# Audio transformer: tokenizer, multi-head attention, and a routed feed-forward layer

A Trainium2 kernel in raw Bass, and a series of changes to it. Each change is traced through the code, then its result is given.

The kernel runs three stages, `tokenize`, `attend` and `feed_forward`, each a software pipeline over blocks in which every engine has its own program and semaphores alone order the engines. In `attend`, body i of each engine works on several blocks at once: Pool and SP prepare and transpose blocks ahead, PE forms maxima for blocks i + 1 and i + 2 and scores for block i, and later steps finish blocks i - 1 to i - 3. PE writes scores into `p_s` and `p_s5`, row maxima products into `p_ma` and `p_mb`, and shares `p_z` between the qkv product and the output projection. ACT turns scores into `probs` and copies `p_z` out, DVE reduces the maxima and adds the residual, and SP issues every transposing DMA. `kt` has four slots and `qt`, `qm` and `probs` have two, so counts such as `pe_s0[3]` and `pe_mb[1]` tell SP when a slot may be overwritten.

## The inputs

The reference program's inputs, by name, type and shape:

~~~text
x: float32 [128, 256, 192]
L0_tok_W_w: float32 [192, 192]
L0_tok_W_b: float32 [192]
L0_tok_b: float32 [192]
L0_tok_V_w: float32 [1, 192]
L0_tok_V_b: float32 [1]
L0_tok_P_w: float32 [192, 192]
L0_tok_P_b: float32 [192]
L0_attn_w_qkv: float32 [576, 192]
L0_attn_w_proj: float32 [192, 192]
L0_attn_b_proj: float32 [192]
L0_ffn_router_w: float32 [192, 4]
L0_ffn_router_b: float32 [4]
L0_ffn_w1: float32 [4, 192, 192]
L0_ffn_b1: float32 [4, 192]
L0_ffn_w2: float32 [4, 192, 192]
L0_ffn_b2: float32 [4, 192]
~~~

## The kernel

This version passes the check below. Parts that the changes do not touch are left out, as marked.

~~~python
import numpy as np
import concourse.bass as bass
from concourse import mybir
from contextlib import ExitStack
F32 = mybir.dt.float32
F16 = mybir.dt.float16
BF16 = mybir.dt.bfloat16
ALU = mybir.AluOpType
ACT = mybir.ActivationFunctionType
AX = mybir.AxisListType
C = 192
CA, CB = 128, 64
NT = 128
NP = 127
NS = 112
S = 256
HEADS, GRP, QUAD = 8, 2, 4
G8 = C // HEADS // 3
SCALE = float(C // HEADS) ** -0.5
EPS = 1e-5
NE = 4
HID = 192
HCH = NE * HID // 128
FAR = 2.0 ** 15
G = 4
SPLITS = (("wqkv", 512), ("wproj", C), ("wrouter", NE), ("w1", NE * HID))
def seen(count):
    return max(count, 0) if isinstance(count, int) else count
def within(x, n):
    return not isinstance(x, int) or 0 <= x < n
class Tensors:
    pass
def tokenize(nc, t, dram, NB):
    NG = NB // G
    with ExitStack() as ctx:
        sb = lambda name, shape, dt=F32: ctx.enter_context(nc.sbuf_tensor(name, shape, dt))
        ps = lambda name, shape, dt=F32: ctx.enter_context(nc.psum_tensor(name, shape, dt))
        sem = lambda name: ctx.enter_context(nc.semaphore(name))
# ... lines 39 to 78 left out
        def loop(eng, body):
            for i in range(-1, 3):
                body(i, i % 2, i // 2)
            pairs = (NG - 5) // 2
            with eng.Fori(0, pairs) as j:
                body(j * 2 + 3, 1, j + 1)
                body(j * 2 + 4, 0, j + 2)
            for i in range(3 + 2 * pairs, NG + 3):
                body(i, i % 2, i // 2)
        @block.sync
        def _(sp):
            xt_d = dram["xt"]
            def load_xt(g, par):
                if within(g, NG):
                    sp.wait_ge(pool_split, seen(g * 4 - 4))
                    for dst, lo, hi in ((xt_a[:, par], 0, CA), (xt_b[0:CB, par], CA, C), (xt_b[CB:128, par], CA, C)):
                        src = xt_d[bass.ds(g, 1), :, lo:hi, :].rearrange("g b c s -> c (g b) s")
                        sp.dma_start(dst, src).then_inc(xt_in[par], 16)
            for dst, src in ((wtf[0][:, :], dram["wt"][0:128, :]), (wtf[1][:, :], dram["wt"][128:256, :]),
                             (btf[CB:128, :], dram["bt"][CB:128, :]), (tokf[CB:128, :], dram["tok"][CB:128, :])):
                sp.dma_start(dst, src).then_inc(tok_loaded, 16)
            load_xt(0, 0)
            for dst, src in ((t.vw[:, :], dram["vw"]), (t.vb[:, :], dram["vb"])):
                sp.dma_start(dst, src).then_inc(row_loaded, 16)
            load_xt(1, 1)
            for name, parts in splits:
                for k, w in enumerate(parts):
                    sp.dma_start(w[:, :], dram[name][128 * k:128 * (k + 1), :]).then_inc(loaded, 16)
            for dst, src in ((bprojf[:, :], dram["bproj"]), (b2f[:, :], dram["b2"]),
                             (t.brouter[:, :], dram["brouter"]), (t.b1[:, :], dram["b1"]),
                             (w2f[:, :, :], dram["w2"].rearrange("(c p) d -> p c d", p=128))):
                sp.dma_start(dst, src).then_inc(loaded, 16)
            def body(i, par, half):
                if not isinstance(i, int) or i >= 0:
                    load_xt(i + 2, par)
            loop(sp, body)
        @block.tensor
        def _(pe):
            pe.wait_ge(tok_made, 4)
            pe.wait_ge(built, 3)
            ahi, alo, both, low = t.wt
            def project(par, k, odd):
                o, cols = pa[k % 2][:, odd, 0:2 * C], slice(odd * 128, (odd + 1) * 128)
                nc.tensor.matmul(o, xa_hi[:, par, k, cols], ahi[:, :], start=True, stop=False)
# ... lines 123 to 126 left out
            def body(i, par, half):
                for k in range(G):
                    n, two = i * G + k, k % 2
                    if within(n, NB):
                        if k % 2 == 0:
                            pe.wait_ge(pool_split, seen(i * 4 + 2 + 2 * (k // 2)))
                        pe.wait_ge(act_z, seen(n - 1))
                        project(par, k, 0)
                    if k == 1 and within(i - 1, NG):
                        pe.wait_ge(dve_score, seen(i * G))
                        nc.tensor.matmul(p_down, t.below[:, :], score[:, 1 - par, :, 0:2],
                                         start=True, stop=True).then_inc(pe_down, 1)
                    if k == 3 and within(i - 1, NG):
                        pe.wait_ge(dve_weight, seen(i))
                        nc.tensor.matmul(p_up, t.above[:, :], weight[:, 1 - par, :, 2:4],
                                         start=True, stop=True).then_inc(pe_up, 1)
                    if within(n, NB):
                        project(par, k, 1).then_inc(pe_a, 1)
                    u = n - 2 * G
                    if within(u, NB):
                        pe.wait_ge(dve_band, seen(u + 1))
                        pe.wait_ge(act_h, seen(u - 1))
                        for odd in range(2):
                            last = nc.tensor.matmul(ph[two][:, 0:C], band[:, two, odd, :], zs[:, par, k, odd, :],
                                                    start=(odd == 0), stop=(odd == 1))
                        last.then_inc(pe_h, 1)
            loop(pe, body)
        @block.scalar
        def _(act):
            def split(i, par, half, k):
                if within(i + 1, NG):
                    two = slice(k // 2 * 2, k // 2 * 2 + 2)
# ... lines 159 to 165 left out
            def body(i, par, half):
                for k in range(G):
                    n, two = i * G + k, k % 2
                    if within(n, NB):
                        act.wait_ge(pe_a, seen(n + 1))
                        act.wait_ge(dve_score, seen(n - 1))
                        nc.scalar.activation(tanhs[:, two, :].rearrange("p (o c) -> p o c", o=2), pa[two][:, :, 0:C], ACT.Tanh).then_inc(act_tanh, 1)
                    split(i, par, half, k)
                    if within(n, NB):
                        act.wait_ge(pe_h, seen(n - 2 * G + 1))
                        nc.scalar.activation(zs[:, par, k, :, :], pa[two][:, :, C:2 * C], ACT.Copy).then_inc(act_z, 1)
                    u = n - 2 * G - 1
                    if within(u, NB):
                        act.wait_ge(pe_h, seen(u + 1))
                        nc.scalar.activation(t.h[:, bass.ds(u * C, C)], ph[1 - two][:, 0:C], ACT.Copy).then_inc(act_h, 1)
                    if k == 1 and within(i - 1, NG):
                        act.wait_ge(dve_shifted, seen(i))
                        nc.scalar.activation(expo[:, :, :], shifted[:, :, :], ACT.Exp).then_inc(act_exp, 1)
            loop(act, body)
        @block.vector
        def _(dve):
# ... lines 187 to 236 left out
            def softmax(i, par, step):
# ... lines 238 to 240 left out
                if step == 0:
# ... lines 242 to 244 left out
                    dve.wait_ge(dve_right, seen(2 * i - 1))
                    nc.vector.tensor_reduce(least[:, :], score[:, par, :, :], AX.X, ALU.max, negate=True).then_inc(dve_right, 1)
                    dve.wait_ge(dve_right, seen(2 * i))
                    nc.vector.tensor_tensor(shifted[:, :, :], score[:, par, :, :],
# ... lines 249 to 261 left out
            def body(i, par, half):
                for k in range(G):
# ... lines 264 to 288 left out
                    if within(u, NB):
                        dve.wait_ge(act_h, seen(u + 1))
                        nc.vector.bn_stats(t.stats[:, bass.ds(u * 6, 6)], t.h[:, bass.ds(u * C, C)]).then_inc(dve_stats, 1)
                    if isinstance(i, int) and 2 <= n < 12:
                        later_weights(n - 2)
# ... lines 294 to 332 left out
            def body(i, par, half):
                for k in range(G):
                    n, two = i * G + k, k % 2
                    u = n - 2 * G + 1
                    if within(u, NB):
                        up, kk = (par, k + 1) if k < G - 1 else (1 - par, 0)
                        if k == G - 1:
                            pool.wait_ge(dve_weight, seen(i))
                        pool.wait_ge(dve_band, seen(u - 1))
                        if k == 1 and within(i, NG):
                            pool.wait_ge(pool_split, seen(i * 4 + 4))
                        if k == 3 and within(i + 1, NG):
                            pool.wait_ge(pool_split, seen(i * 4 + 6))
                        nc.gpsimd.tensor_tensor(diag[:, 1 - two, :, :], t.ident[:, :].unsqueeze(1).broadcast_to([128, 2, 128]),
                                                weight[:, up, kk, 0:2].unsqueeze(2).broadcast_to([128, 2, 128]), ALU.mult)\
                            .then_inc(pool_diag, 1)
                    if k % 2 == 0 and within(u, NB):
                        pool.wait_ge(pool_diag, seen(u + 1))
                    if k == 0:
                        piece(i, par, 3)
                    else:
                        piece(i + 1, 1 - par, k - 1)
            loop(pool, body)
def norm_terms(nc, t, NB, name):
    with ExitStack() as ctx:
        sb = lambda n, shape: ctx.enter_context(nc.sbuf_tensor(name + n, shape, F32))
        step, var_made, root_made = (ctx.enter_context(nc.semaphore(name + n)) for n in ("step", "var_made", "root_made"))
# ... lines 360 to 387 left out
        def _(act):
            act.wait_ge(var_made, 1)
            nc.scalar.activation(root[:, :], var[:, :], ACT.Sqrt).then_inc(root_made, 1)
def attend(nc, t, NB):
    with ExitStack() as ctx:
        sb = lambda name, shape, dt=F32: ctx.enter_context(nc.sbuf_tensor(name, shape, dt))
        ps = lambda name, shape, dt=F32: ctx.enter_context(nc.psum_tensor(name, shape, dt))
        sem = lambda name: ctx.enter_context(nc.semaphore(name))
        U = 4
        NQ, NK = 3 * HEADS, 3 * HEADS
        K0 = NQ * 32
        scaled, moved = sb("scaled", [128, C]), sb("moved", [128, 1])
        hn = sb("hn", [128, C])
        hx = sb("hx", [128, 2, 2 * C], F16)
        ay = sb("ay", [128, 2 * C], F16)
        att = sb("att", [128, C])
        xt = sb("xt", [128, 3, 128], F16)
        yt = sb("yt", [128, 3, 128], F16)
        raw = sb("raw", [128, 5 * HEADS, G8])
        qk = sb("qk", [128, 2, K0 + NK * 32], F16)
        vn = sb("vn", [128, U, 3 * HEADS * 32])
        kt = sb("kt", [128, U, 3, GRP, 128], F16)
        qt = sb("qt", [128, 2, 2, GRP, 128], F16)
        qm = sb("qm", [128, 2, 3, GRP, 128], F16)
# ... lines 412 to 416 left out
        ones16 = sb("ones16", [128, 128], F16)
        p_ma = ps("p_maxa", [128, 8, 128])
        p_mb = ps("p_maxb", [128, 4, 128])
        p_s = [ps("p_s0", [128, 4, 128]), ps("p_s1", [128, 4, 128])]
        p_s5 = ps("p_s5", [128, 4, 128])
        p_o = ps("p_o", [128, 4, 128])
        p_z = ps("p_z", [128, 512])
        def slots(ring, first, n):
            return qk[:, ring, first:first + n * 32].rearrange("p (s d) -> p s d", d=32)
        consts, zeros, sp_ready = sem("consts"), sem("zeros"), sem("sp_ready")
        pool_scaled, pool_xhi, pool_x = sem("pool_scaled"), sem("pool_xhi"), sem("pool_x")
        pool_yhi, pool_y = sem("pool_yhi"), sem("pool_y")
        pool_khigh, pool_k, pool_qhigh, pool_q, pool_q5 = (sem(n) for n in ("pool_khigh", "pool_k", "pool_qhigh", "pool_q", "pool_q5"))
        dma_x, dma_k, dma_q, dma_y, dma_qm = (sem(n) for n in ("dma_x", "dma_k", "dma_q", "dma_y", "dma_qm"))
        pe_qkv, act_qk, act_v = sem("pe_qkv"), sem("act_qk"), sem("act_v")
        pe_ma = [sem(f"pe_ma{u}") for u in range(4)]
        pe_mb = [sem(f"pe_mb{u}") for u in range(4)]
        dve_ma = [sem(f"dve_ma{u}") for u in range(4)]
        dve_mb = [sem(f"dve_mb{u}") for u in range(4)]
        dve_min = sem("dve_min")
        pe_half = [sem(f"pe_half{u}") for u in range(4)]
        pe_s1 = [sem(f"pe_s1{u}") for u in range(4)]
        pe_s0 = [sem(f"pe_s0{u}") for u in range(4)]
        act_e5, act_e1, act_e0 = ([sem(f"act_e{n}{u}") for u in range(4)] for n in (5, 1, 0))
        pe_pv = sem("pe_pv")
        act_ot, pe_on, dve_inv, dve_att = sem("act_ot"), sem("pe_on"), sem("dve_inv"), sem("dve_att")
        pe_proj, dve_h = sem("pe_proj"), sem("dve_h")
        block = ctx.enter_context(nc.Block())
        def loop(eng, body):
            for i in range(-4, 3):
                body(i, i % U)
            rounds = (NB - 7) // U
            with eng.Fori(0, rounds) as j:
                for r in range(U):
                    body(j * U + (3 + r), (3 + r) % U)
            for i in range(3 + U * rounds, NB + 3):
                body(i, i % U)
        @block.sync
        def _(sp):
            def ready(signal, count):
                sp.wait_ge(signal, count)
                sp.sem_inc(sp_ready, 1)
            def body(i, r):
                if within(i + 3, NB):
                    ready(pool_x, seen(i + 4))
                    if within(i + 2, NB):
                        ready(pe_qkv, seen(i + 3))
                    sp.dma_start_transpose(xt[:, :, :], hx[:, (r + 1) % 2, :]).then_inc(dma_x, 16)
                if within(i + 2, NB):
                    if within(i + 1, NB):
                        ready(pe_ma[2], seen(2 * (i + 2)))
                    if within(i, NB):
                        ready(pe_ma[1], seen(2 * (i + 1)))
                        ready(pe_mb[1], seen(i + 1))
                    if within(i - 2, NB):
                        ready(pe_s0[3], seen(i - 1))
                    ready(pool_k, seen(i + 3))
                    sp.dma_start_transpose(kt[:, (r + 2) % U].rearrange("p k g n -> p (k g) n"), qk[:, r % 2, K0:K0 + 768]).then_inc(dma_k, 16)
                    ready(pool_q, seen(i + 3))
                    sp.dma_start_transpose(qt[:, r % 2].rearrange("p k g n -> p (k g) n"), qk[:, r % 2, 0:512]).then_inc(dma_q, 16)
                if within(i - 2, NB):
                    ready(pool_y, seen(i - 1))
                    if within(i - 3, NB):
                        ready(pe_proj, seen(i - 2))
                    sp.dma_start_transpose(yt[:, :, :], ay[:, :]).then_inc(dma_y, 16)
                if within(i + 1, NB):
                    ready(dve_min, seen(i + 2))
                    ready(pool_q5, seen(i + 2))
                    if within(i - 1, NB):
                        ready(pe_s0[3], seen(i))
                    sp.dma_start_transpose(qm[:, (r + 1) % 2].rearrange("p v g n -> p (v g) n"), qk[:, (r + 1) % 2, 0:768]).then_inc(dma_qm, 16)
            loop(sp, body)
        def z_reader(i, use):
            while not isinstance(i, int) or i >= -4:
                i, use = (i, 0) if use else (i - 1, 1)
                if use == 0 and within(i + 3, NB):
                    return act_v, i + 4
                if use == 1 and within(i - 2, NB):
                    return dve_h, i - 1
            return consts, 0
        @block.tensor
        def _(pe):
            full = lambda j: slice(32 * j, 32 * j + 32)
            short = lambda j: slice(32 * j, 32 * j + 24)
            def products(i, r, u):
                g, lo = u // 2, 2 * (u % 2)
                ahead, gm = (1, 1) if u < 2 else (2, 0)
                bm, rk, rq = i + ahead, (r + ahead) % U, (r + ahead) % 2
                a, b, c, d = lo, lo + 1, 2 - lo, 3 - lo
                fourth, fifth = (c, d) if u < 2 else (d, c)
                has_s, has_m = within(i, NB), within(bm, NB)
                def score(o, j, kind, versions, half=g):
                    return nc.tensor.matmul(o, kt[full(j), r, kind, half, :], qm[full(j), r % 2, versions, half, :],
                                            start=True, stop=True, skip_group_check=True)
                def maximum(o, j, kind, cols, half=gm):
                    return nc.tensor.matmul(o, qt[short(j), rq, kind, half, :], kt[short(j), rk, cols, half, :],
                                            start=True, stop=True, skip_group_check=True)
                def large(do):
                    if do:
                        if u == 2:
                            pe.wait_ge(dma_k, seen(16 * (bm + 1)))
                            pe.wait_ge(dma_q, seen(16 * (bm + 1)))
                        pe.wait_ge(dve_ma[u - 1], seen(i + 2 if u < 3 else i + 3))
                        maximum(p_ma[:, 0:3, :], c, 1, slice(0, 3)).then_inc(pe_ma[u], 1)
                        maximum(p_ma[:, 4:7, :], d, 1, slice(0, 3)).then_inc(pe_ma[u], 1)
                def odd(do):
                    if do:
                        score(p_s[1][:, 2:4, :], b, 1, slice(0, 3, 2)).then_inc(pe_s1[u], 1)
                        pe.wait_ge(act_e5[u - 1] if u else act_e5[3], seen(i + 1 if u else i))
                        score(p_s5[:, 0:2, :], fifth, 2, slice(1, 3), 0)
                        score(p_s5[:, 2:4, :], fifth, 2, slice(1, 3), 1).then_inc(pe_half[u], 1)
                if has_s:
                    if u == 0:
                        pe.wait_ge(dma_qm, seen(16 * (i + 1)))
                    pe.wait_ge(act_e1[u - 1] if u else act_e1[3], seen(i + 1 if u else i))
                    score(p_s[1][:, 0:2, :], b, 0, slice(0, 2))
                if u == 2:
                    odd(has_s)
                    large(has_m)
                else:
                    large(has_m)
                    odd(has_s)
                if has_s:
                    pe.wait_ge(act_e0[u - 1] if u else act_e0[3], seen(i + 1 if u else i))
                    score(p_s[0][:, 0:2, :], a, 0, slice(0, 2))
                    score(p_s[0][:, 2:4, :], a, 1, slice(0, 3, 2)).then_inc(pe_s0[u], 1)
                if has_m:
                    pe.wait_ge(dve_mb[u - 1], seen(i + 2 if u < 3 else i + 3))
                    maximum(p_mb[:, 0:2, :], fourth, 0, slice(0, 2), 0)
                    maximum(p_mb[:, 2:4, :], fourth, 0, slice(0, 2), 1).then_inc(pe_mb[u], 1)
            def rows(o, x, name, bias=None):
                wa, wl, wb, wbl = t.split[name]
                nc.tensor.matmul(o, x[:, 0, :], wa[:, :], start=True, stop=False)
                nc.tensor.matmul(o, x[:, 0, :], wl[:, :], start=False, stop=False)
                nc.tensor.matmul(o, x[:, 1, :], wb[:, :], start=False, stop=False)
                nc.tensor.matmul(o, x[:, 1, :], wbl[:, :], start=False, stop=False)
                if bias is not None:
                    nc.tensor.matmul(o, ones16[:, :], bias[:, :], start=False, stop=False)
                return nc.tensor.matmul(o, x[:, 2, :], t.third[name][:, :], start=False, stop=True)
            def qkv_begin(i):
                wa, wl, wb, wbl = t.split["wqkv"]
                if within(i + 3, NB):
                    pe.wait_ge(dma_x, seen(16 * (i + 4)))
                    pe.wait_ge(*z_reader(i, 0))
                    nc.tensor.matmul(p_z[:, :], xt[:, 0, :], wa[:, :], start=True, stop=False)
                    nc.tensor.matmul(p_z[:, :], xt[:, 0, :], wl[:, :], start=False, stop=False)
                    nc.tensor.matmul(p_z[:, :], xt[:, 1, :], wb[:, :], start=False, stop=False)
            def qkv_end(i):
                if within(i + 3, NB):
                    nc.tensor.matmul(p_z[:, :], xt[:, 1, :], t.split["wqkv"][3][:, :], start=False, stop=False)
                    nc.tensor.matmul(p_z[:, :], xt[:, 2, :], t.third["wqkv"][:, :], start=False, stop=True).then_inc(pe_qkv, 1)
            def proj(i):
                if within(i - 2, NB):
                    pe.wait_ge(dma_y, seen(16 * (i - 1)))
                    pe.wait_ge(*z_reader(i, 1))
                    rows(p_z[:, 0:C], yt, "wproj", t.bproj).then_inc(pe_proj, 1)
            def outputs(b, r, g, kind):
                if within(b, NB):
                    if kind == 0:
                        pe.wait_ge(act_e0[2 * g + 1], seen(b + 1))
                        if g == 0:
                            pe.wait_ge(act_v, seen(b + 1))
                            pe.wait_ge(dve_att, seen(b))
                    if kind == 2 and g == 0:
                        pe.wait_ge(act_e5[3], seen(b + 1))
                    blocks = (slice(0, 2), slice(0, 3, 2), slice(1, 3))[kind]
                    for j in range(QUAD):
                        src = kind * 256 + 64 * j + 16 * g
                        last = nc.tensor.matmul(p_o[32 * j:32 * j + 32, blocks, :], vn[0:NP, r, src:src + 32],
                                                probs[0:NP, r % 2, QUAD * g + j, kind * 256:(kind + 1) * 256]
                                                .rearrange("p (x q) -> p x q", x=2),
                                                start=(kind == 0 and g == 0), stop=(kind == 2 and g == 1), skip_group_check=True)
                    if kind == 2 and g == 1:
                        last.then_inc(pe_pv, 1)
            def outputs_t(i):
                if within(i - 1, NB):
                    pe.wait_ge(act_ot, seen(i))
                    for x in range(3):
                        last = nc.tensor.transpose(p_o[:, x, :], ot[:, x, :], t.ident[:, :])
                    last.then_inc(pe_on, 1)
            def body(i, r):
                before = (r - 1) % U
                if isinstance(i, int) and i == -2:
                    pe.wait_ge(consts, 3)
                products(i, r, 0)
                outputs(i - 1, before, 0, 2)
                outputs(i - 1, before, 1, 0)
                products(i, r, 1)
                outputs(i - 1, before, 1, 1)
                outputs(i - 1, before, 1, 2)
                qkv_begin(i)
                qkv_end(i)
                products(i, r, 2)
                outputs_t(i)
                products(i, r, 3)
                proj(i)
                outputs(i, r, 0, 0)
                outputs(i, r, 0, 1)
            loop(pe, body)
        @block.scalar
        def _(act):
            def exponentials(i, r, u):
                if within(i, NB):
                    h = 2 * u
                    act.wait_ge(pe_s1[u], seen(i + 1))
                    nc.scalar.activation(probs[:, r % 2, h + 1, 0:512], p_s[1][:, :, :].rearrange("p x n -> p (x n)"), ACT.Exp,
                                         scale=SCALE).then_inc(act_e1[u], 1)
                    act.wait_ge(pe_half[u], seen(i + 1))
                    fifth = (3, 1, 2, 0)[u]
                    nc.scalar.activation(probs[:, r % 2, fifth:HEADS:QUAD, 512:768],
                                         p_s5[:, :, :].rearrange("p (h x) n -> p h (x n)", h=2), ACT.Exp, scale=SCALE).then_inc(act_e5[u], 1)
                    act.wait_ge(pe_s0[u], seen(i + 1))
                    nc.scalar.activation(probs[:, r % 2, h, 0:512], p_s[0][:, :, :].rearrange("p x n -> p (x n)"), ACT.Exp,
                                         scale=SCALE).then_inc(act_e0[u], 1)
            def body(i, r):
                exponentials(i, r, 0)
                exponentials(i, r, 1)
                if within(i - 1, NB):
                    act.wait_ge(pe_pv, seen(i))
                    nc.scalar.activation(ot[:, :, :], p_o[:, 0:3, :], ACT.Copy).then_inc(act_ot, 1)
                if within(i + 3, NB):
                    act.wait_ge(pe_qkv, seen(i + 4))
                    if isinstance(i, int) and i == -3:
                        act.wait_ge(consts, 3)
                    if within(i + 2, NB):
                        act.wait_ge(pool_q, seen(i + 3))
                    nc.scalar.activation(raw[:, :, :].rearrange("p s d -> p (s d)"), p_z[:, 0:320], ACT.Copy).then_inc(act_qk, 1)
                    nc.scalar.activation(vn[:, (r + 3) % U, :].rearrange("p (s d) -> p s d", d=32)[:, :, 0:G8],
                                         p_z[:, 320:512].rearrange("p (s d) -> p s d", d=G8), ACT.Copy).then_inc(act_v, 1)
                exponentials(i, r, 2)
                exponentials(i, r, 3)
            loop(act, body)
        @block.vector
        def _(dve):
            nc.vector.memset(qk[:, :, :].rearrange("p m n -> p (m n)"), 0.0)
            nc.vector.memset(vn[:, :, :].rearrange("p m n -> p (m n)"), 0.0).then_inc(zeros, 1)
            nc.vector.memset(ones16[:, :], 1.0).then_inc(consts, 1)
            dve.wait_ge(zeros, 1)
            for ring in range(2):
                last = nc.vector.memset(slots(ring, K0, NK)[:, :, 24:25], 1.0)
            last.then_inc(consts, 1)
            nc.vector.memset(vn[:, :, :].rearrange("p m (s d) -> p (m s) d", d=32)[:, :, G8:G8 + 1], 1.0).then_inc(consts, 1)
            def maxima(i, r, u):
                bm, pair = (i + 1, 2 + (1 - u)) if u < 2 else (i + 2, 1 - (u - 2))
                fourth = (2, 0, 3, 1)[u]
                q = (r + 1) % 2 if u < 2 else r % 2
                if within(bm, NB):
                    dve.wait_ge(pe_ma[u], seen(2 * (bm + 1)))
                    nc.vector.tensor_reduce(top[:, q, 6 * pair:6 * pair + 6].rearrange("p (e k) -> p e k", e=2),
                                            p_ma[:, :, :].rearrange("p (e k) n -> p e k n", e=2)[:, :, 0:3, 0:NP],
                                            AX.X, ALU.max, negate=True).then_inc(dve_ma[u], 1)
                    dve.wait_ge(pe_mb[u], seen(bm + 1))
                    nc.vector.tensor_reduce(top[:, q, 24 + 4 * fourth:28 + 4 * fourth], p_mb[:, :, 0:NP], AX.X, ALU.max, negate=True)\
                        .then_inc(dve_mb[u], 1)
            def body(i, r):
                maxima(i, r, 0)
                maxima(i, r, 1)
                if within(i + 1, NB):
                    dve.wait_ge(dve_mb[1], seen(i + 2))
                    got = top[:, (r + 1) % 2]
                    of5 = got[:, 0:24].rearrange("p (h k) -> p k h", k=3)
                    of4 = got[:, 24:40].rearrange("p (j g k) -> p k g j", g=2, k=2)
                    low = slots((r + 1) % 2, 0, NQ)[:, :, 24].rearrange("p (x h) -> p x h", x=3)
                    nc.vector.tensor_tensor(low[:, 0].rearrange("p (g j) -> p g j", g=2), of4[:, 0], of4[:, 1], ALU.min)
                    nc.vector.tensor_tensor(low[:, 1:3], of5[:, 0:2], of5[:, 2:3].broadcast_to([128, 2, HEADS]), ALU.min).then_inc(dve_min, 1)
                if within(i - 3, NB):
                    dve.wait_ge(dve_h, seen(i - 2))
                    nc.vector.bn_stats(t.stats[:, bass.ds((i - 3) * 6, 6)], t.h[:, bass.ds((i - 3) * C, C)])
                maxima(i, r, 2)
                if within(i - 1, NB):
                    dve.wait_ge(pe_on, seen(i))
                    on = p_o[:, 0:3, :].rearrange("p x (h d) -> p x h d", d=16)
                    nc.vector.reciprocal(inv[:, :, :], on[:, :, :, G8]).then_inc(dve_inv, 1)
                    dve.wait_ge(dve_inv, seen(i))
                    dve.wait_ge(pool_y, seen(i - 1))
                    nc.vector.tensor_tensor(att[:, :].rearrange("p (x h d) -> p x h d", x=3, d=G8), on[:, :, :, 0:G8],
                                            inv[:, :, :].unsqueeze(3).broadcast_to([128, 3, HEADS, G8]), ALU.mult).then_inc(dve_att, 1)
                maxima(i, r, 3)
                if within(i - 2, NB):
                    b = i - 2
                    dve.wait_ge(pe_proj, seen(b + 1))
                    nc.vector.tensor_tensor(t.h[:, bass.ds(b * C, C)], p_z[:, 0:C], t.h[:, bass.ds(b * C, C)], ALU.add).then_inc(dve_h, 1)
            loop(dve, body)
        @block.gpsimd
        def _(pool):
            nc.gpsimd.memset(one[:, :], 1.0)
            def halves(i, r):
                ring, both = (r + 1) % 2, 2 * HEADS
                q, k = slots(ring, 0, NQ), slots(ring, K0, NK)
                twice = lambda v, n: v.unsqueeze(2).broadcast_to([128, n, 2, G8])
                times = lambda n: one[:, :].unsqueeze(2).unsqueeze(3).broadcast_to([128, n, 2, G8])
# ... lines 708 to 714 left out
                pool.wait_ge(pool_khigh, seen(i + 4))
                nc.gpsimd.tensor_tensor(k[:, :, 16:24], raw[:, both:, :], k[:, :, 0:8], ALU.subtract).then_inc(pool_k, 1)
                if within(i + 1, NB):
                    pool.wait_ge(dma_qm, seen(16 * (i + 2)))
                nc.gpsimd.tensor_tensor(q[:, 0:both, :].rearrange("p s (z d) -> p s z d", z=2)[:, :, :, 0:G8],
                                        twice(raw[:, 0:both, :], both), times(both), ALU.mult).then_inc(pool_qhigh, 1)
                pool.wait_ge(pool_qhigh, seen(i + 4))
                nc.gpsimd.tensor_tensor(q[:, 0:both, 8:16], raw[:, 0:both, :], q[:, 0:both, 0:8], ALU.subtract).then_inc(pool_q, 1)
                pool.wait_ge(pool_q, seen(i + 4))
                nc.gpsimd.tensor_tensor(q[:, both:NQ, 0:24], q[:, HEADS:both, 0:24],
                                        one[:, :].unsqueeze(2).broadcast_to([128, HEADS, 24]), ALU.mult).then_inc(pool_q5, 1)
            def body(i, r):
                if within(i + 4, NB):
                    b = i + 4
                    nc.gpsimd.tensor_tensor(scaled[:, :], t.h[:, bass.ds(b * C, C)], t.rstd[:, bass.ds(b, 1)].broadcast_to([128, C]), ALU.mult)
                    nc.gpsimd.tensor_copy(moved[:, :], t.shift[:, bass.ds(b, 1)]).then_inc(pool_scaled, 1)
                    pool.wait_ge(pool_scaled, seen(b + 1))
                    nc.gpsimd.tensor_tensor(hn[:, :], scaled[:, :], moved[:, :].broadcast_to([128, C]), ALU.add)
                    if within(i + 2, NB):
                        pool.wait_ge(dma_x, seen(16 * (i + 3)))
                    nc.gpsimd.tensor_tensor(hx[:, r % 2, 0:C], scaled[:, :], moved[:, :].broadcast_to([128, C]), ALU.add).then_inc(pool_xhi, 1)
                    pool.wait_ge(pool_xhi, seen(b + 1))
                    nc.gpsimd.tensor_tensor(hx[:, r % 2, C:2 * C], hn[:, :], hx[:, r % 2, 0:C], ALU.subtract).then_inc(pool_x, 1)
                if within(i + 3, NB):
                    halves(i, r)
                if within(i - 1, NB):
                    pool.wait_ge(dve_att, seen(i))
                    if within(i - 2, NB):
                        pool.wait_ge(dma_y, seen(16 * (i - 1)))
                    nc.gpsimd.tensor_tensor(ay[:, 0:C], att[:, :], one[:, :].broadcast_to([128, C]), ALU.mult).then_inc(pool_yhi, 1)
                    pool.wait_ge(pool_yhi, seen(i))
                    nc.gpsimd.tensor_tensor(ay[:, C:2 * C], att[:, :], ay[:, 0:C], ALU.subtract).then_inc(pool_y, 1)
            loop(pool, body)
def feed_forward(nc, t, dram, NB):
    NG = NB // G
    NW = G * NT
    U = 4
    with ExitStack() as ctx:
        sb = lambda name, shape, dt=F32: ctx.enter_context(nc.sbuf_tensor(name, shape, dt))
        ps = lambda name, shape, dt=F32: ctx.enter_context(nc.psum_tensor(name, shape, dt))
        sem = lambda name: ctx.enter_context(nc.semaphore(name))
        hn = sb("f_hn", [128, 2, C])
        hx = sb("f_hx", [128, 2, G, 2 * C], F16)
        xt = sb("f_xt", [128, U, G, 3, 128], F16)
        res = sb("f_res", [128, U, G, C])
        pk = sb("f_pk", [128, U, G, 128], F16)
# ... lines 761 to 787 left out
        def loop(eng, body):
            for i in range(-2, 3):
                body(i, i % U, (i - 1) // 2)
            rounds = (NG - 5) // U
            with eng.Fori(0, rounds) as j:
                for r in range(U):
                    body(j * U + (3 + r), (3 + r) % U, j * 2 + (2 + r) // 2)
            for i in range(3 + U * rounds, NG + 1):
                body(i, i % U, (i - 1) // 2)
        @block.sync
        def _(sp):
            def ready(signal, count):
                sp.wait_ge(signal, count)
                sp.sem_inc(sp_ready, 1)
            def turn_x(i, r):
# ... lines 803 to 812 left out
            def body(i, r, half):
                if isinstance(i, int) and i < 0:
                    turn_x(i, r)
                if within(i - 1, NG):
                    ready(dve_y, seen(i * G))
                    for lo, hi in ((0, NS), (NS, NP)):
                        dst = dram["out"][bass.ds(i - 1, 1), :, lo:hi, :].rearrange("g b p d -> p (g b) d")
                        sp.dma_start(dst, out_sb[lo:hi, (r - 1) % 2, :, :]).then_inc(stored[(r - 1) % 2], 16)
                if within(i + 1, NG):
                    ready(dve_pick, seen(i + 2))
                    ready(pool_x, seen((i + 2) * G))
                    if within(i - 1, NG):
                        ready(pe_w[HCH - 1], seen(i))
                        ready(pe_w2[0], seen(i))
                    sp.dma_start_transpose(pkt[:, (r + 1) % 2], pk[:, (r + 1) % U].rearrange("p g n -> p (g n)")).then_inc(dma_pk, 16)
                if not isinstance(i, int) or i >= 0:
                    turn_x(i, r)
            loop(sp, body)
            for par in range(2):
                sp.wait_ge(stored[par], 32 * ((NG + 1 - par) // 2))
        @block.tensor
        def _(pe):
# ... lines 835 to 849 left out
            def up(i, r, c):
                if within(i, NG):
# ... lines 852 to 863 left out
                    nc.tensor.matmul(o, wc[:, cols], x[:, :, 2, :], start=False, stop=False)
                    nc.tensor.matmul(o, wbl[:, cols], pkt[:, r % 2], start=False, stop=True).then_inc(pe_w[c], 1)
            def down(g, ring, c):
                if within(g, NG):
# ... lines 868 to 880 left out
            def body(i, r, half):
                for c in range(HCH):
                    up(i, r, c)
                    if c == 0:
                        router(i, r)
                    if c < 2:
                        down(i - 1, (r - 1) % 2, c + HCH - 2)
                    else:
                        down(i, r % 2, c - 2)
            loop(pe, body)
        @block.scalar
        def _(act):
            def norm(i, k):
                n = (i + 2) * G + k
                if within(i + 2, NG):
# ... lines 896 to 898 left out
                    nc.scalar.activation(hn[:, k % 2, :], t.h[:, bass.ds(n * C, C)], ACT.Identity,
                                         scale=t.rstd[:, bass.ds(n, 1)], bias=t.shift[:, bass.ds(n, 1)]).then_inc(act_ln, 1)
            def body(i, r, half):
                for c in range(HCH):
                    if c < G:
                        norm(i, c)
                    if within(i, NG):
                        act.wait_ge(pe_w[c], seen(i + 1))
                        if c >= 2:
                            act.wait_ge(dve_lo[c - 2], seen(i + 1))
                        else:
                            act.wait_ge(dve_lo[c + HCH - 2], seen(i))
                        nc.scalar.activation(gel[:, c % 2, :], p_w[c % 3][:, :], ACT.Gelu, bias=t.b1[:, c:c + 1]).then_inc(act_g[c], 1)
                        act.wait_ge(act_g[c], seen(i + 1))
                        if c >= 3:
                            act.wait_ge(pe_w2[c - 3], seen(i + 1))
                        elif c < 2:
                            act.wait_ge(pe_w2[c + 3], seen(i))
                        else:
                            act.wait_ge(pe_y, seen(i * G))
                        nc.scalar.activation(ghi[:, c % 3, :], gel[:, c % 2, :], ACT.Copy).then_inc(act_hi[c], 1)
# ... lines 920 to 976 left out
            def body(i, r, half):
                low(i, 0)
                for k in range(G):
                    output(i, r, half, k)
                low(i, 1)
                choose(i, r)
                for c in range(2, HCH):
                    low(i, c)
# ... lines 985 to 988 left out
            def body(i, r, half):
                if not within(i + 2, NG):
                    return
                first = isinstance(i, int) and i < 0
                if isinstance(i, int) and i <= 0:
                    pool.wait_ge(consts, i + 3)
                for k in range(G):
                    n = (i + 2) * G + k
                    ring = (r + 2) % U
                    x = hx[:, r % 2, k, :]
                    pool.wait_ge(act_ln, seen(n + 1))
                    if k == 0 and within(i, NG):
                        pool.wait_ge(dma_x, seen(16 * (i + 1)))
                    if k == 0 and within(i - 2, NG):
                        pool.wait_ge(dma_pk, seen(16 * (i - 1)))
                        pool.wait_ge(dve_y, seen((i - 1) * G))
                    if not first:
                        nc.gpsimd.tensor_tensor(x[:, 0:C], hn[:, k % 2, :], one[:, :].broadcast_to([128, C]), ALU.mult).then_inc(pool_hi, 1)
                    nc.gpsimd.tensor_tensor(res[:, ring, k, :], t.h[:, bass.ds(n * C, C)], hn[:, k % 2, :], ALU.add)
                    last = nc.gpsimd.tensor_tensor(pk[:, ring, k, 0:CB], hn[:, k % 2, CA:C], one[:, :].broadcast_to([128, CB]), ALU.mult)
                    if first:
                        last.then_inc(pool_x, 1)
                    else:
                        pool.wait_ge(pool_hi, seen(n + 1 - 2 * G))
                        nc.gpsimd.tensor_tensor(x[:, C:2 * C], hn[:, k % 2, :], x[:, 0:C], ALU.subtract).then_inc(pool_x, 1)
            loop(pool, body)
def audio_tower(nc, dram, NB):
    t = Tensors()
    with ExitStack() as ctx:
        sb = lambda name, shape, dt=F32: ctx.enter_context(nc.sbuf_tensor(name, shape, dt))
# ... lines 1019 to 1032 left out
        with ExitStack() as first:
            own = lambda name, shape: first.enter_context(nc.sbuf_tensor(name, shape, F32))
            t.below, t.above = own("below", [128, 128]), own("above", [128, 128])
            half = lambda name, shape: first.enter_context(nc.sbuf_tensor(name, shape, F16))
# ... lines 1037 to 1043 left out
def kernel(x, L0_tok_W_w, L0_tok_W_b, L0_tok_b, L0_tok_V_w, L0_tok_V_b, L0_tok_P_w, L0_tok_P_b,
# ... lines 1045 to 1049 left out
    NB = x.shape[0]
# ... lines 1051 to 1077 left out
    dram = {n: nc.dram_tensor("in_" + n, a.shape, mybir.dt.from_np(a.dtype), kind="ExternalInput").ap() for n, a in arr.items()}
    dram["out"] = nc.dram_tensor("out", (NB // G, G, NP, C), F32, kind="ExternalOutput").ap()
# ... lines 1080 to 1083 left out
~~~

## The check

Each version is built for the chip and then run in the instruction-level simulator with its race detector on. The run must end, and the outputs must be finite and agree with the reference within bounds. A version can fail by a data race (a PSUM bank conflict among them), a semaphore race, a deadlock, NaN or inf, wrong values, a read of memory that it has not written, or a refusal by the build. The simulator fills memory that was never written with NaN and refuses most reads of bytes that still belong to an earlier tile.

## Change 1, to the kernel above

~~~diff
--- before.py
+++ after.py
@@ -463,16 +463,14 @@
                         ready(pe_qkv, seen(i + 3))
                     sp.dma_start_transpose(xt[:, :, :], hx[:, (r + 1) % 2, :]).then_inc(dma_x, 16)
                 if within(i + 2, NB):
-                    if within(i + 1, NB):
-                        ready(pe_ma[2], seen(2 * (i + 2)))
+                    ready(pool_k, seen(i + 3))
+                    if within(i - 2, NB):
+                        ready(pe_s0[3], seen(i - 1))
+                    sp.dma_start_transpose(kt[:, (r + 2) % U].rearrange("p k g n -> p (k g) n"), qk[:, r % 2, K0:K0 + 768]).then_inc(dma_k, 16)
+                    ready(pool_q, seen(i + 3))
                     if within(i, NB):
                         ready(pe_ma[1], seen(2 * (i + 1)))
                         ready(pe_mb[1], seen(i + 1))
-                    if within(i - 2, NB):
-                        ready(pe_s0[3], seen(i - 1))
-                    ready(pool_k, seen(i + 3))
-                    sp.dma_start_transpose(kt[:, (r + 2) % U].rearrange("p k g n -> p (k g) n"), qk[:, r % 2, K0:K0 + 768]).then_inc(dma_k, 16)
-                    ready(pool_q, seen(i + 3))
                     sp.dma_start_transpose(qt[:, r % 2].rearrange("p k g n -> p (k g) n"), qk[:, r % 2, 0:512]).then_inc(dma_q, 16)
                 if within(i - 2, NB):
                     ready(pool_y, seen(i - 1))
@@ -530,12 +528,19 @@
                         pe.wait_ge(dma_qm, seen(16 * (i + 1)))
                     pe.wait_ge(act_e1[u - 1] if u else act_e1[3], seen(i + 1 if u else i))
                     score(p_s[1][:, 0:2, :], b, 0, slice(0, 2))
-                if u == 2:
-                    odd(has_s)
-                    large(has_m)
-                else:
-                    large(has_m)
-                    odd(has_s)
+                if has_m:
+                    if u == 2:
+                        pe.wait_ge(dma_k, seen(16 * (bm + 1)))
+                        pe.wait_ge(dma_q, seen(16 * (bm + 1)))
+                    pe.wait_ge(dve_ma[u - 1], seen(i + 2 if u < 3 else i + 3))
+                    maximum(p_ma[:, 0:3, :], c, 1, slice(0, 3)).then_inc(pe_ma[u], 1)
+                    maximum(p_ma[:, 4:7, :], d, 1, slice(0, 3)).then_inc(pe_ma[u], 1)
+                if has_s:
+                    score(p_s[1][:, 2:4, :], b, 1, slice(0, 3, 2)).then_inc(pe_s1[u], 1)
+                if has_s:
+                    pe.wait_ge(act_e5[u - 1] if u else act_e5[3], seen(i + 1 if u else i))
+                    score(p_s5[:, 0:2, :], fifth, 2, slice(1, 3), 0)
+                    score(p_s5[:, 2:4, :], fifth, 2, slice(1, 3), 1).then_inc(pe_half[u], 1)
                 if has_s:
                     pe.wait_ge(act_e0[u - 1] if u else act_e0[3], seen(i + 1 if u else i))
                     score(p_s[0][:, 0:2, :], a, 0, slice(0, 2))
@@ -553,18 +558,11 @@
                 if bias is not None:
                     nc.tensor.matmul(o, ones16[:, :], bias[:, :], start=False, stop=False)
                 return nc.tensor.matmul(o, x[:, 2, :], t.third[name][:, :], start=False, stop=True)
-            def qkv_begin(i):
-                wa, wl, wb, wbl = t.split["wqkv"]
+            def qkv(i):
                 if within(i + 3, NB):
                     pe.wait_ge(dma_x, seen(16 * (i + 4)))
                     pe.wait_ge(*z_reader(i, 0))
-                    nc.tensor.matmul(p_z[:, :], xt[:, 0, :], wa[:, :], start=True, stop=False)
-                    nc.tensor.matmul(p_z[:, :], xt[:, 0, :], wl[:, :], start=False, stop=False)
-                    nc.tensor.matmul(p_z[:, :], xt[:, 1, :], wb[:, :], start=False, stop=False)
-            def qkv_end(i):
-                if within(i + 3, NB):
-                    nc.tensor.matmul(p_z[:, :], xt[:, 1, :], t.split["wqkv"][3][:, :], start=False, stop=False)
-                    nc.tensor.matmul(p_z[:, :], xt[:, 2, :], t.third["wqkv"][:, :], start=False, stop=True).then_inc(pe_qkv, 1)
+                    rows(p_z[:, :], xt, "wqkv").then_inc(pe_qkv, 1)
             def proj(i):
                 if within(i - 2, NB):
                     pe.wait_ge(dma_y, seen(16 * (i - 1)))
@@ -604,9 +602,8 @@
                 products(i, r, 1)
                 outputs(i - 1, before, 1, 1)
                 outputs(i - 1, before, 1, 2)
-                qkv_begin(i)
-                qkv_end(i)
                 products(i, r, 2)
+                qkv(i)
                 outputs_t(i)
                 products(i, r, 3)
                 proj(i)
@@ -634,6 +631,7 @@
                 if within(i - 1, NB):
                     act.wait_ge(pe_pv, seen(i))
                     nc.scalar.activation(ot[:, :, :], p_o[:, 0:3, :], ACT.Copy).then_inc(act_ot, 1)
+                exponentials(i, r, 2)
                 if within(i + 3, NB):
                     act.wait_ge(pe_qkv, seen(i + 4))
                     if isinstance(i, int) and i == -3:
@@ -643,7 +641,6 @@
                     nc.scalar.activation(raw[:, :, :].rearrange("p s d -> p (s d)"), p_z[:, 0:320], ACT.Copy).then_inc(act_qk, 1)
                     nc.scalar.activation(vn[:, (r + 3) % U, :].rearrange("p (s d) -> p s d", d=32)[:, :, 0:G8],
                                          p_z[:, 320:512].rearrange("p (s d) -> p s d", d=G8), ACT.Copy).then_inc(act_v, 1)
-                exponentials(i, r, 2)
                 exponentials(i, r, 3)
             loop(act, body)
         @block.vector
@@ -670,6 +667,9 @@
                         .then_inc(dve_mb[u], 1)
             def body(i, r):
                 maxima(i, r, 0)
+                if within(i - 3, NB):
+                    dve.wait_ge(dve_h, seen(i - 2))
+                    nc.vector.bn_stats(t.stats[:, bass.ds((i - 3) * 6, 6)], t.h[:, bass.ds((i - 3) * C, C)])
                 maxima(i, r, 1)
                 if within(i + 1, NB):
                     dve.wait_ge(dve_mb[1], seen(i + 2))
@@ -679,9 +679,6 @@
                     low = slots((r + 1) % 2, 0, NQ)[:, :, 24].rearrange("p (x h) -> p x h", x=3)
                     nc.vector.tensor_tensor(low[:, 0].rearrange("p (g j) -> p g j", g=2), of4[:, 0], of4[:, 1], ALU.min)
                     nc.vector.tensor_tensor(low[:, 1:3], of5[:, 0:2], of5[:, 2:3].broadcast_to([128, 2, HEADS]), ALU.min).then_inc(dve_min, 1)
-                if within(i - 3, NB):
-                    dve.wait_ge(dve_h, seen(i - 2))
-                    nc.vector.bn_stats(t.stats[:, bass.ds((i - 3) * 6, 6)], t.h[:, bass.ds((i - 3) * C, C)])
                 maxima(i, r, 2)
                 if within(i - 1, NB):
                     dve.wait_ge(pe_on, seen(i))
~~~

The change reorders the `kt` and `qt` transposes and their waits, drops the wait on `pe_ma[2]`, inlines `large` and `odd`, and moves the qkv product, `exponentials(i, r, 2)` and `bn_stats`. Two things are to be checked: whether each `dma_k` count is waited for before the next `kt` transpose adds to it, and whether `products(i, r, 2)` can finish before `act_v` of that iteration.

In body i - 1, `products` with `u == 2` waits for `dma_k` at 16(i + 2), because `bm` is i + 1. The `kt` transpose of SP body i raises it to 16(i + 3). SP first passes `ready(pe_qkv, seen(i + 3))`, signalled by the last matmul of `qkv(i - 1)`, which PE now issues after that wait. The last trip that transposes `kt` turns no `xt`; there `pool_k` counts a subtraction that reads `raw`, copied by ACT after the same `pe_qkv` count. Each count is waited for first. The `kt` slot held block i - 2, whose last score `pe_s0[3]` counts at i - 1; `qt` still waits for `pe_mb[1]` at i + 1, the last maximum on its slot.

`products(i, r, 2)` waits for ACT counts of unit 1, for `dve_ma[1]` and `dve_mb[1]` at i + 2, and for transposes needing `pool_k` and `pool_q` at i + 3, from Pool body i - 1. None follows `act_v` of body i. ACT runs `exponentials(i, r, 2)` before it waits for `pe_qkv` at i + 4, and `qkv(i)` needs no exponential of unit 2 of block i. `bn_stats` keeps its `dve_h` wait. Nothing circles.

Verdict: it passes the check.

Result: the version passed the check.

## Change 2, on top of change 1

This one passes the check and is taken as given; a later change starts from it.

~~~diff
--- before.py
+++ after.py
@@ -509,20 +509,6 @@
                 def maximum(o, j, kind, cols, half=gm):
                     return nc.tensor.matmul(o, qt[short(j), rq, kind, half, :], kt[short(j), rk, cols, half, :],
                                             start=True, stop=True, skip_group_check=True)
-                def large(do):
-                    if do:
-                        if u == 2:
-                            pe.wait_ge(dma_k, seen(16 * (bm + 1)))
-                            pe.wait_ge(dma_q, seen(16 * (bm + 1)))
-                        pe.wait_ge(dve_ma[u - 1], seen(i + 2 if u < 3 else i + 3))
-                        maximum(p_ma[:, 0:3, :], c, 1, slice(0, 3)).then_inc(pe_ma[u], 1)
-                        maximum(p_ma[:, 4:7, :], d, 1, slice(0, 3)).then_inc(pe_ma[u], 1)
-                def odd(do):
-                    if do:
-                        score(p_s[1][:, 2:4, :], b, 1, slice(0, 3, 2)).then_inc(pe_s1[u], 1)
-                        pe.wait_ge(act_e5[u - 1] if u else act_e5[3], seen(i + 1 if u else i))
-                        score(p_s5[:, 0:2, :], fifth, 2, slice(1, 3), 0)
-                        score(p_s5[:, 2:4, :], fifth, 2, slice(1, 3), 1).then_inc(pe_half[u], 1)
                 if has_s:
                     if u == 0:
                         pe.wait_ge(dma_qm, seen(16 * (i + 1)))
~~~

## Change 3, on top of change 2

~~~diff
--- before.py
+++ after.py
@@ -527,14 +527,14 @@
                     pe.wait_ge(act_e5[u - 1] if u else act_e5[3], seen(i + 1 if u else i))
                     score(p_s5[:, 0:2, :], fifth, 2, slice(1, 3), 0)
                     score(p_s5[:, 2:4, :], fifth, 2, slice(1, 3), 1).then_inc(pe_half[u], 1)
+                if has_m:
+                    pe.wait_ge(dve_mb[u - 1], seen(i + 2 if u < 3 else i + 3))
+                    maximum(p_mb[:, 0:2, :], fourth, 0, slice(0, 2), 0)
+                    maximum(p_mb[:, 2:4, :], fourth, 0, slice(0, 2), 1).then_inc(pe_mb[u], 1)
                 if has_s:
                     pe.wait_ge(act_e0[u - 1] if u else act_e0[3], seen(i + 1 if u else i))
                     score(p_s[0][:, 0:2, :], a, 0, slice(0, 2))
                     score(p_s[0][:, 2:4, :], a, 1, slice(0, 3, 2)).then_inc(pe_s0[u], 1)
-                if has_m:
-                    pe.wait_ge(dve_mb[u - 1], seen(i + 2 if u < 3 else i + 3))
-                    maximum(p_mb[:, 0:2, :], fourth, 0, slice(0, 2), 0)
-                    maximum(p_mb[:, 2:4, :], fourth, 0, slice(0, 2), 1).then_inc(pe_mb[u], 1)
             def rows(o, x, name, bias=None):
                 wa, wl, wb, wbl = t.split[name]
                 nc.tensor.matmul(o, x[:, 0, :], wa[:, :], start=True, stop=False)
@@ -627,6 +627,7 @@
                     nc.scalar.activation(raw[:, :, :].rearrange("p s d -> p (s d)"), p_z[:, 0:320], ACT.Copy).then_inc(act_qk, 1)
                     nc.scalar.activation(vn[:, (r + 3) % U, :].rearrange("p (s d) -> p s d", d=32)[:, :, 0:G8],
                                          p_z[:, 320:512].rearrange("p (s d) -> p s d", d=G8), ACT.Copy).then_inc(act_v, 1)
+                exponentials(i, r, 2)
                 exponentials(i, r, 3)
             loop(act, body)
         @block.vector
~~~

The change issues the `p_mb` maxima before the `p_s[0]` scores in `products` and adds a call of `exponentials(i, r, 2)` after the copies out of `p_z`. Two things are to be checked: whether the wait on `dve_mb` can always be met before `pe_s0[u]` is incremented, and whether `act_e1[2]`, `act_e5[2]` and `act_e0[2]` rise per block as their waits assume.

`products(i, r, u)` asks for `dve_mb[u - 1]`, which `maxima` signals from the `p_mb` products of the unit before; for u equal to 0 that is unit 3 of body i - 1. DVE needs no score of unit u to get there, so this wait can be met before `pe_s0[u]`.

ACT already calls `exponentials(i, r, 2)` ahead of the copies, and the added line calls it again after them. `act_e1[2]`, `act_e5[2]` and `act_e0[2]` rise by 2 per block where PE counts 1. For block 0 the first call brings `act_e1[2]` to 1, so PE may write `p_s[1]` in `products(0, r, 3)`. ACT waits for `pe_qkv`, signalled before those writes, copies `p_z`, finds `pe_s1[2]` already at 1 and reads `p_s[1]` again.

`p_s[1]` is 512 fp32 values per partition, one bank. The Trainium skill's page "PSUM — Partial Sum Buffer" says that a PE write and a ScalarE read there collide without arbitration. The call also rewrites its `probs` slot unordered, which is a second clash.

Verdict: it fails with a data race.

Result: the version failed with a data race.

~~~text
PsumBankConflict: PSUM bank conflict (core 0): Activation READ(p_s1) and the earlier PE WRITE(p_s1) both use PSUM bank 4, partitions 0-31, and nothing orders them: the earlier instruction is PE instruction #1678 and engine Activation is only synchronized with PE instructions through #1674. Two engines may not access one 2048-byte PSUM bank within the same 32-partition quadrant at the same time, reads included and whether or not their bytes overlap (here partitions 0-127 on PE and 0-127 on Activation): the bank is one single-ported RAM per partition and the hardware does not arbitrate. On trn2 the NEFF runs to completion and NRT reports TRAINIUM_NC_ERROR_TYPE_PSUM_COLLISION (NRT_EXEC_COMPLETED_WITH_ERR, code 1004), a colliding read can return corrupted data and a colliding Activation or DVE write is mostly dropped; measured for every pairing of a PE write, an Activation read or write and a DVE read or write in one block, clean across quadrants and across banks. Order the two with a semaphore wait, or put them on different banks. (neuron-cc's scheduler fences such pairs, in a pass concourse does not run; Tile serializes the accesses to each PSUM bank.)
[cut]
~~~

## Change 4, on top of change 1

~~~diff
--- before.py
+++ after.py
@@ -463,14 +463,16 @@
                         ready(pe_qkv, seen(i + 3))
                     sp.dma_start_transpose(xt[:, :, :], hx[:, (r + 1) % 2, :]).then_inc(dma_x, 16)
                 if within(i + 2, NB):
-                    ready(pool_k, seen(i + 3))
-                    if within(i - 2, NB):
-                        ready(pe_s0[3], seen(i - 1))
-                    sp.dma_start_transpose(kt[:, (r + 2) % U].rearrange("p k g n -> p (k g) n"), qk[:, r % 2, K0:K0 + 768]).then_inc(dma_k, 16)
-                    ready(pool_q, seen(i + 3))
+                    if within(i + 1, NB):
+                        ready(pe_ma[2], seen(2 * (i + 2)))
                     if within(i, NB):
                         ready(pe_ma[1], seen(2 * (i + 1)))
                         ready(pe_mb[1], seen(i + 1))
+                    if within(i - 2, NB):
+                        ready(pe_s0[3], seen(i - 1))
+                    ready(pool_k, seen(i + 3))
+                    sp.dma_start_transpose(kt[:, (r + 2) % U].rearrange("p k g n -> p (k g) n"), qk[:, r % 2, K0:K0 + 768]).then_inc(dma_k, 16)
+                    ready(pool_q, seen(i + 3))
                     sp.dma_start_transpose(qt[:, r % 2].rearrange("p k g n -> p (k g) n"), qk[:, r % 2, 0:512]).then_inc(dma_q, 16)
                 if within(i - 2, NB):
                     ready(pool_y, seen(i - 1))
@@ -558,11 +560,18 @@
                 if bias is not None:
                     nc.tensor.matmul(o, ones16[:, :], bias[:, :], start=False, stop=False)
                 return nc.tensor.matmul(o, x[:, 2, :], t.third[name][:, :], start=False, stop=True)
-            def qkv(i):
+            def qkv_begin(i):
+                wa, wl, wb, wbl = t.split["wqkv"]
                 if within(i + 3, NB):
                     pe.wait_ge(dma_x, seen(16 * (i + 4)))
                     pe.wait_ge(*z_reader(i, 0))
-                    rows(p_z[:, :], xt, "wqkv").then_inc(pe_qkv, 1)
+                    nc.tensor.matmul(p_z[:, :], xt[:, 0, :], wa[:, :], start=True, stop=False)
+                    nc.tensor.matmul(p_z[:, :], xt[:, 0, :], wl[:, :], start=False, stop=False)
+                    nc.tensor.matmul(p_z[:, :], xt[:, 1, :], wb[:, :], start=False, stop=False)
+            def qkv_end(i):
+                if within(i + 3, NB):
+                    nc.tensor.matmul(p_z[:, :], xt[:, 1, :], t.split["wqkv"][3][:, :], start=False, stop=False)
+                    nc.tensor.matmul(p_z[:, :], xt[:, 2, :], t.third["wqkv"][:, :], start=False, stop=True).then_inc(pe_qkv, 1)
             def proj(i):
                 if within(i - 2, NB):
                     pe.wait_ge(dma_y, seen(16 * (i - 1)))
@@ -602,8 +611,9 @@
                 products(i, r, 1)
                 outputs(i - 1, before, 1, 1)
                 outputs(i - 1, before, 1, 2)
+                qkv_begin(i)
+                qkv_end(i)
                 products(i, r, 2)
-                qkv(i)
                 outputs_t(i)
                 products(i, r, 3)
                 proj(i)
@@ -631,7 +641,6 @@
                 if within(i - 1, NB):
                     act.wait_ge(pe_pv, seen(i))
                     nc.scalar.activation(ot[:, :, :], p_o[:, 0:3, :], ACT.Copy).then_inc(act_ot, 1)
-                exponentials(i, r, 2)
                 if within(i + 3, NB):
                     act.wait_ge(pe_qkv, seen(i + 4))
                     if isinstance(i, int) and i == -3:
@@ -641,6 +650,7 @@
                     nc.scalar.activation(raw[:, :, :].rearrange("p s d -> p (s d)"), p_z[:, 0:320], ACT.Copy).then_inc(act_qk, 1)
                     nc.scalar.activation(vn[:, (r + 3) % U, :].rearrange("p (s d) -> p s d", d=32)[:, :, 0:G8],
                                          p_z[:, 320:512].rearrange("p (s d) -> p s d", d=G8), ACT.Copy).then_inc(act_v, 1)
+                exponentials(i, r, 2)
                 exponentials(i, r, 3)
             loop(act, body)
         @block.vector
@@ -667,9 +677,6 @@
                         .then_inc(dve_mb[u], 1)
             def body(i, r):
                 maxima(i, r, 0)
-                if within(i - 3, NB):
-                    dve.wait_ge(dve_h, seen(i - 2))
-                    nc.vector.bn_stats(t.stats[:, bass.ds((i - 3) * 6, 6)], t.h[:, bass.ds((i - 3) * C, C)])
                 maxima(i, r, 1)
                 if within(i + 1, NB):
                     dve.wait_ge(dve_mb[1], seen(i + 2))
@@ -679,6 +686,9 @@
                     low = slots((r + 1) % 2, 0, NQ)[:, :, 24].rearrange("p (x h) -> p x h", x=3)
                     nc.vector.tensor_tensor(low[:, 0].rearrange("p (g j) -> p g j", g=2), of4[:, 0], of4[:, 1], ALU.min)
                     nc.vector.tensor_tensor(low[:, 1:3], of5[:, 0:2], of5[:, 2:3].broadcast_to([128, 2, HEADS]), ALU.min).then_inc(dve_min, 1)
+                if within(i - 3, NB):
+                    dve.wait_ge(dve_h, seen(i - 2))
+                    nc.vector.bn_stats(t.stats[:, bass.ds((i - 3) * 6, 6)], t.h[:, bass.ds((i - 3) * C, C)])
                 maxima(i, r, 2)
                 if within(i - 1, NB):
                     dve.wait_ge(pe_on, seen(i))
~~~

The change restores the earlier transpose waits, the `qkv_begin` and `qkv_end` pair and the earlier places of `exponentials(i, r, 2)` and `bn_stats`, keeping the inlined order in `products`. Two things are to be checked: whether the maxima at `u == 2` can pass their `dma_k` and `dma_q` waits before `pe_s1[2]` is signalled, and whether each `dma_k` count is waited for before its next increment.

At `u == 2` PE waits for `dma_k` and `dma_q` at 16(i + 3) and `dve_ma[1]` at i + 2 before the score that signals `pe_s1[2]`. SP body i makes both DMA counts after `pool_x` at i + 4, `pe_qkv` at i + 3, `pe_ma[2]` at 2(i + 2), `pe_ma[1]` and `pe_mb[1]` for block i, `pe_s0[3]` at i - 1, and `pool_k` and `pool_q` at i + 3. Every one is signalled in body i - 1 or earlier. `dve_ma[1]` comes from `maxima(i, r, 1)`, fed by `products(i, r, 1)`. ACT's copies wait for `qkv_end(i)`, which PE issues before `products(i, r, 2)`. Nothing here needs `pe_s1[2]` of block i, so the waits pass.

The `kt` transpose of SP body i lifts `dma_k` from 16(i + 2) to 16(i + 3). PE's wait for 16(i + 2) stands in body i - 1, ahead of the two maxima that bring `pe_ma[2]` to 2(i + 2). SP demands that value before `kt`, and `qt` is issued later still. At i equal to -2 no earlier count exists. Both counts hold.

Verdict: it passes the check.

Result: the version passed the check.
